# A change to a kernel

A Trainium2 kernel in Tile for eight cores. Each change is traced through the code before it is run; then its result is given, and at the end why.

## The reference

~~~python
import numpy as np
import jax
import jax.numpy as jnp
def _softmax(x, axis=-1):
    return jax.nn.softmax(x, axis=axis)
def _gelu(x):
    return jax.nn.gelu(x, approximate=True)
def _silu(x):
    return jax.nn.silu(x)
def _sigmoid(x):
    return jax.nn.sigmoid(x)
def _layernorm(x, axis=-1, eps=1e-05):
    m = jnp.mean(x, axis=axis, keepdims=True)
    v = jnp.var(x, axis=axis, keepdims=True)
    return (x - m) / jnp.sqrt(v + eps)
def _scatter_add(tgt, idx, src, axis=0):
    return tgt.at[idx].add(src)
def _segment_sum(src, seg, n):
    return jax.ops.segment_sum(src, seg, n)
kernel_name = 'mk_macaron_d1_jaxref_r8_658e68'
def setup_float32(seed: int=0):
    np.random.seed(seed)
    _w = jnp.asarray
    def _L0_attn_setup():
        import jax, jax.numpy as jnp
        import numpy as np
        D_MODEL = 128
        N_HEADS = 16
        HEAD_DIM = D_MODEL // N_HEADS
        SCALE = HEAD_DIM ** (-0.5)
        def apply_rotary(x):
            seq_len = x.shape[-2]
            freqs = 10000.0 ** (jnp.arange(0, HEAD_DIM, 2.0, dtype=jnp.float32) / HEAD_DIM)
            t = jnp.arange(seq_len, dtype=jnp.float32)
            angles = t[:, None] * freqs[None, :]
            sin = jnp.sin(angles)[None, None]
            cos = jnp.cos(angles)[None, None]
            x1, x2 = (x[..., ::2], x[..., 1::2])
            return jnp.concatenate([x1 * cos - x2 * sin, x2 * cos + x1 * sin], axis=-1)
        key = jax.random.key(0)
        ks = jax.random.split(key, 5)
        B, T = (2, 256)
        std = D_MODEL ** (-0.5)
        return {'x': jax.random.normal(ks[0], (B, T, D_MODEL), dtype=jnp.float32), 'qkv_w': jax.random.normal(ks[1], (D_MODEL, 3 * D_MODEL), dtype=jnp.float32) * std, 'qkv_b': jnp.zeros((3 * D_MODEL,), dtype=jnp.float32), 'out_w': jax.random.normal(ks[2], (D_MODEL, D_MODEL), dtype=jnp.float32) * std, 'out_b': jnp.zeros((D_MODEL,), dtype=jnp.float32)}
    _L0_attn_in = _L0_attn_setup()
    def _L0_ffn_setup():
        import jax, jax.numpy as jnp
        import numpy as np
        B, T, C = (4, 256, 128)
        E, F, K = (8, 256, 2)
        key = jax.random.key(0)
        k0, k1, k2, k3 = jax.random.split(key, 4)
        s = lambda d: 1.0 / np.sqrt(d)
        x = jax.random.normal(k0, (B, T, C), dtype=jnp.float32)
        Wr = jax.random.normal(k1, (E, C), dtype=jnp.float32) * s(C)
        W1 = jax.random.normal(k2, (E, 2 * F, C), dtype=jnp.float32) * s(C)
        W2 = jax.random.normal(k3, (E, C, F), dtype=jnp.float32) * s(F)
        return {'x': x, 'Wr': Wr, 'W1': W1, 'W2': W2}
    _L0_ffn_in = _L0_ffn_setup()
    _d = {'L0_attn_x': _L0_attn_in['x'], 'L0_attn_qkv_w': _L0_attn_in['qkv_w'], 'L0_attn_qkv_b': _L0_attn_in['qkv_b'], 'L0_attn_out_w': _L0_attn_in['out_w'], 'L0_attn_out_b': _L0_attn_in['out_b'], 'L0_ffn_Wr': _L0_ffn_in['Wr'], 'L0_ffn_W1': _L0_ffn_in['W1'], 'L0_ffn_W2': _L0_ffn_in['W2']}
    _x0 = _d['L0_attn_x']
    _d['L0_attn_x'] = jax.random.normal(jax.random.fold_in(jax.random.key(0), 1), (4, 1024, 128), dtype=_x0.dtype)
    del _x0
    return _d
def reference_float32(L0_attn_x, L0_attn_qkv_w, L0_attn_qkv_b, L0_attn_out_w, L0_attn_out_b, L0_ffn_Wr, L0_ffn_W1, L0_ffn_W2):
    def _L0_attn_ref(x, qkv_w, qkv_b, out_w, out_b):
        import jax, jax.numpy as jnp
        import numpy as np
        D_MODEL = 128
        N_HEADS = 16
        HEAD_DIM = D_MODEL // N_HEADS
        SCALE = HEAD_DIM ** (-0.5)
        def apply_rotary(x):
            seq_len = x.shape[-2]
            freqs = 10000.0 ** (jnp.arange(0, HEAD_DIM, 2.0, dtype=jnp.float32) / HEAD_DIM)
            t = jnp.arange(seq_len, dtype=jnp.float32)
            angles = t[:, None] * freqs[None, :]
            sin = jnp.sin(angles)[None, None]
            cos = jnp.cos(angles)[None, None]
            x1, x2 = (x[..., ::2], x[..., 1::2])
            return jnp.concatenate([x1 * cos - x2 * sin, x2 * cos + x1 * sin], axis=-1)
        B, T, D = x.shape
        qkv = x @ qkv_w + qkv_b
        q, k, v = jnp.split(qkv, 3, axis=-1)
        def to_heads(a):
            return a.reshape(B, T, N_HEADS, HEAD_DIM).transpose(0, 2, 1, 3)
        q, k, v = (to_heads(q), to_heads(k), to_heads(v))
        q = apply_rotary(q)
        k = apply_rotary(k)
        scores = jnp.einsum('bhqd,bhkd->bhqk', q, k) * SCALE
        weights = jax.nn.softmax(scores, axis=-1)
        attn = jnp.einsum('bhqk,bhkd->bhqd', weights, v)
        attn = attn.transpose(0, 2, 1, 3).reshape(B, T, D)
        return attn @ out_w + out_b
    def _L0_ffn_ref(x, Wr, W1, W2):
        import jax, jax.numpy as jnp
        import numpy as np
        B, T, C = (4, 256, 128)
        E, F, K = (8, 256, 2)
        Bb, Tt, Cc = x.shape
        flat = x.reshape(-1, Cc)
        N = flat.shape[0]
        logits = flat @ Wr.T
        weights, ids = jax.lax.top_k(logits, K)
        weights = jax.nn.softmax(weights, axis=-1)
        rows = jnp.arange(N)[:, None]
        router_weights = jnp.zeros((N, E), dtype=flat.dtype).at[rows, ids].add(weights)
        h = jnp.einsum('nc,efc->nef', flat, W1)
        val, gate = (h[..., :F], h[..., F:])
        act = val * jax.nn.silu(gate)
        expert_outputs = jnp.einsum('nef,ecf->nec', act, W2)
        out = jnp.einsum('nec,ne->nc', expert_outputs, router_weights)
        return out.reshape(Bb, Tt, Cc)
    x = L0_attn_x
    x = x + 0.5 * _L0_ffn_ref(_layernorm(x, axis=-1), L0_ffn_Wr, L0_ffn_W1, L0_ffn_W2)
    x = x + _L0_attn_ref(_layernorm(x, axis=-1), L0_attn_qkv_w, L0_attn_qkv_b, L0_attn_out_w, L0_attn_out_b)
    x = x + 0.5 * _L0_ffn_ref(_layernorm(x, axis=-1), L0_ffn_Wr, L0_ffn_W1, L0_ffn_W2)
    return x
_drawn_inputs = setup_float32
def setup_float32(seed=0):
    import zlib
    import numpy as np
    out = dict(_drawn_inputs(seed))
    spreads = {'L0_attn_qkv_b': (0.0, 0.1), 'L0_attn_out_b': (0.0, 0.1)}
    factors = {}
    for name, (base, spread) in spreads.items():
        noise = np.random.default_rng([zlib.crc32(name.encode()), seed]).standard_normal(out[name].shape)
        drawn = base * np.exp(spread * noise) if base else spread * noise
        out[name] = jnp.asarray(drawn.astype(out[name].dtype))
    for name, factor in factors.items():
        out[name] = (out[name] * factor).astype(out[name].dtype)
    return out
def setup_inputs():
    return {k: jnp.asarray(v).astype(jnp.bfloat16) for k, v in setup_float32(0).items()}
def reference(**inputs):
    out = reference_float32(**{k: v.astype(jnp.float32) for k, v in inputs.items()})
    return jax.tree.map(lambda v: v.astype(jnp.bfloat16), out)
~~~

## The kernel

This version passes the check below. Parts that the changes do not touch are left out, as marked.

~~~python
from contextlib import ExitStack
import numpy as np
import ml_dtypes
import concourse.bass as bass
import concourse.tile as tile
from concourse import mybir
from concourse.mybir import EngineType
from concourse.libnrt import (
    TRN2_NUM_CORES_PER_NODE,
    PhysicalAddress,
    get_dma_mask_from_physical,
    logical_to_physical_core_id,
)
from concourse.kernels.custom_comms.operand import DstId, remote_transfer
AF = mybir.ActivationFunctionType
ALU = mybir.AluOpType
BF = mybir.dt.bfloat16
F32 = mybir.dt.float32
I32 = mybir.dt.int32
NODE = TRN2_NUM_CORES_PER_NODE
GROUP = [list(range(8))]
SCALE = 8.0 ** -0.5
SAFE = 64.0
def input_shard_spec():
    return {"L0_attn_x": (("core_a", "core_b"), "hbm", None)}
def host_consts():
# ... lines 27 to 32 left out
    for half in range(2):
        tok = half * 512 + (4 * np.arange(128)[None, :] + np.arange(4)[:, None]).reshape(-1)
        for p in range(128):
            s, i = (p % 8) // 4, p % 4
            tab[half, p, 0] = cos[tok, i]
            tab[half, p, 1] = sin[tok, i] * (-1.0 if s == 0 else 1.0)
    ident = np.eye(128).astype(ml_dtypes.bfloat16)
    mask = np.zeros((128, 16), f32)
    for p in range(128):
        mask[p, p // 8] = 1.0
    return tab, ident, mask
def phys_of(arm, rank):
    first = arm.logical - arm.logical % 8
    return logical_to_physical_core_id(first + rank, arm.node_id_4, trn_type="TRN2")
def kernel(tc, ins, outs):
# ... lines 48 to 54 left out
    tab_d = nc.inline_tensor(tab_np, name="ropetab")
    ident_d = nc.inline_tensor(ident_np, name="ident")
    mask_d = nc.inline_tensor(mask_np, name="hmask")
    pid = nc.sync.partition_id()
# ... lines 59 to 63 left out
    QG = [(0, 0), (0, 1), (1, 0), (1, 1)]
    OG = [(0, 1), (1, 2), (3, 1)]
    with ExitStack() as st:
        cp = st.enter_context(tc.sbuf_pool(name="const", bufs=1))
        wp = st.enter_context(tc.sbuf_pool(name="work", bufs=2))
        cur = {}
        last_sil = []
        def psum_phase(a, b):
# ... lines 72 to 79 left out
            for tags in (a, b):
                for tag, bufs in tags.items():
                    if tag in "gc":
                        cur[tag][0].tile([128, 512], F32, name=tag, bufs=bufs)
        def slot(tag, shape, dt):
            tag = cur["map"].get(tag, tag)
            pool, bufs = cur[tag]
            return pool.tile(shape, dt, name=tag, bufs=bufs)
        def order(after, before):
            tc.add_manual_dep(
                after.ins, before.ins.name, mybir.DependencyInfo(mybir.DependencyClass.NoSync, mybir.DependencyReason.DATA)
            )
        def drain(gen):
            while True:
                try:
                    next(gen)
                except StopIteration as end:
                    return end.value
        yp = st.enter_context(tc.psum_pool(name="yp", bufs=1, reuse_waits="tile"))
        psum_phase({"g": 2, "c": 2}, {"v": 2})
        xb = cp.tile([128, 4, 128], BF, name="xb")
        nc.sync.dma_start(out=xb[:], in_=x[0].rearrange("(p t) c -> p t c", t=4))
        ident = cp.tile([128, 128], BF, name="ident")
        nc.scalar.dma_start(out=ident[:], in_=ident_d[:, :])
        wrn = cp.tile([8, 128], BF, name="wrn")
        nc.scalar.dma_start(out=wrn[:], in_=wr[:, :])
        w1T = [cp.tile([128, 2, 2, 2, 128], BF, name=f"w1T{k}") for k in range(4)]
        w2T = [cp.tile([128, 8, 128], BF, name=f"w2T{b}") for b in range(2)]
        w1f = w1.rearrange("e f c -> (e f) c")
        w2f = w2.rearrange("e c f -> (e c) f")
        def load_w1(k):
            nc.sync.dma_start_transpose(
                out=w1T[k][:].rearrange("p e v b f -> p (e v b f)"), in_=w1f[k * 1024 : (k + 1) * 1024, :]
            )
        def load_w2(b):
            nc.sync.dma_start_transpose(out=w2T[b][:].rearrange("p e c -> p (e c)"), in_=w2f[:, b * 128 : (b + 1) * 128])
# ... lines 116 to 121 left out
        Qm = [cp.tile([128, 16, 256], BF, name=f"Qm{g}") for g in range(2)]
        for g in range(2):
            nc.gpsimd.memset(Qm[g][:].bitcast(F32), 0.0)
        wqkv = cp.tile([128, 384], BF, name="wqkv")
        nc.gpsimd.dma_start(out=wqkv[:], in_=qkv_w[:, :])
        brow = cp.tile([1, 512], BF, name="brow")
        nc.gpsimd.dma_start(out=brow[:, 0:384], in_=qkv_b[None, :])
        nc.gpsimd.dma_start(out=brow[:, 384:512], in_=out_b[None, :])
        tab = cp.tile([128, 2, 512], F32, name="tab")
        nc.sync.dma_start(out=tab[:], in_=tab_d[bass.ds(pid % 2, 1), :, :, :].rearrange("o p a n -> p (o a) n"))
        bvc = cp.tile([128, 1], BF, name="bvc")
        nc.sync.dma_start(out=bvc[:], in_=qkv_b[256:384].rearrange("(p o) -> p o", o=1))
        hmask = cp.tile([128, 16], F32, name="hmask")
        nc.gpsimd.dma_start(out=hmask[:], in_=mask_d[:, :])
        wo = cp.tile([128, 128], BF, name="wo")
        nc.gpsimd.dma_start(out=wo[:], in_=out_w[:, :])
        def w1s(e, v, b):
            return w1T[e // 2][:, e % 2, v, b, :]
        def w2s(e, b):
            return w2T[b][:, e, :]
        epst = cp.tile([128, 1], F32, name="epst")
        nc.vector.memset(epst[:], 1e-5)
        mhalf = cp.tile([128, 4], F32, name="mhalf")
        nc.vector.memset(mhalf[:], -0.5)
        onec = cp.tile([128, 1], BF, name="onec")
        nc.vector.memset(onec[:], 1.0)
        ones = cp.tile([1, 128], BF, name="ones")
        nc.vector.memset(ones[:], 1.0)
        zeros = cp.tile([128, 512], BF, name="zeros")
        nc.vector.memset(zeros[:], 0.0)
        wrT = cp.tile([128, 8], BF, name="wrT")
        x1 = [cp.tile([128, 2, 128], F32, name=f"x1_{g}") for g in range(2)]
        x2 = [cp.tile([128, 1, 128], F32, name=f"x2_{q}") for q in range(4)]
        res = [cp.tile([128, nt, 128], BF, name=f"res{o}") for o, (_, nt) in enumerate(OG)]
        gath = [cp.tile([128, 8, nt * 128], BF, name=f"gath{o}") for o, (_, nt) in enumerate(OG)]
        KT = [[cp.tile([128, 256], BF, name=f"KT{s}{g}") for g in range(2)] for s in range(2)]
        VA = [[cp.tile([128, 2, 16, 9], BF, name=f"VA{s}{g}") for g in range(2)] for s in range(2)]
        o_n = [cp.tile([128, 1, 128], BF, name=f"o_n{q}") for q in range(4)]
        for g in range(2):
            nc.gpsimd.memset(VA[0][g][:], 1.0)
        identq = cp.tile([128, 2, 128], BF, name="identq")
        def warm(k, tag, after=None, n=256):
            w = yp.tile([128, n], F32, name=tag)
            for _ in range(k):
                mm = nc.tensor.matmul(w[:], lhsT=zeros[:, 0:128], rhs=zeros[:, 0:n], start=True, stop=True)
                if after is not None:
                    order(mm, after)
            return mm
        def act_table(func, after):
            d = wp.tile([1, 1], F32, name="dummy")
            cur["table"] = nc.scalar.activation(d[:], after, func)
            return cur["table"]
        def rsqrt(var, nt, how, table=AF.Silu, after=None):
            r = wp.tile([128, nt], F32, name="rs_r")
            if how == "act":
                cur["sqrt"] = sq = nc.scalar.activation(r[:], var, AF.Sqrt, bias=epst[:], scale=1.0)
                if after is not None:
                    order(sq, after)
                act_table(table, r[0:1, 0:1])
                r2 = wp.tile([128, nt], F32, name="rs_r2")
                nc.vector.reciprocal(out=r2[:], in_=r[:])
                return r2
            cur["pow"] = nc.gpsimd.tensor_tensor(out=r[:], in0=var, in1=mhalf[:, 0:nt], op=ALU.pow)
            return r
        stats_pow = []
        for i in range(6):
            st_ = cp.tile([128, 2, 9], F32, name=f"stats_pow{i}")
# ... lines 189 to 191 left out
        def layernorm_T(*args, **kw):
            return drain(layernorm_gen(*args, **kw))
        def layernorm_gen(src, nt, name, how, table=AF.Silu, after=None, keep=None):
            eps_stats = how == "pow"
            stats = stats_pow.pop(0) if eps_stats else wp.tile([128, nt, 6], F32, name="stats")
            width = 9 if eps_stats else 6
            mv = wp.tile([128, nt, 2], F32, name="mv")
# ... lines 199 to 211 left out
            for g in range(nt // w):
                xn = wp.tile([128, w, 128], BF, name="xn")
                pt = slot("c", [128, w * 128], BF)
                for i in range(w):
                    t = w * g + i
# ... lines 217 to 219 left out
                    )
                    tr = nc.tensor.transpose(pt[:, i * 128 : (i + 1) * 128], xn[:, i, :], ident[:])
                    cur["firsttr" if i == 0 else "tr"] = tr
                    cur["tr3"] = tr
                    if "score" in cur:
                        order(tr, cur["score"])
                xnT = keep or wp.tile([128, w * 128], BF, name=f"xnT{name}", bufs=2)
                cur["xnT"] = nc.vector.tensor_copy(out=xnT[:], in_=pt[:])
                outs_.append(xnT)
            return outs_
        def router(xnTs, nt, dtype=BF):
            lg = slot("c", [128, nt, 8], F32)
            for t in range(nt):
                cur["lg"] = nc.tensor.matmul(
                    lg[:, t, :], lhsT=xnTs[t // 2][:, (t % 2) * 128 : (t % 2) * 128 + 128], rhs=wrT[:], start=True, stop=True
                )
            if "score" in cur:
                order(cur["lg"], cur["score"])
            top = wp.tile([128, nt, 8], F32, name="top")
            for t in range(nt):
                nc.vector.max(out=top[:, t, :], in_=lg[:, t, :])
            ssum = wp.tile([128, nt], F32, name="ssum")
            nc.vector.tensor_add(out=ssum[:], in0=top[:, :, 0], in1=top[:, :, 1])
            th = wp.tile([128, nt, 8], F32, name="th")
# ... lines 244 to 248 left out
            mask = wp.tile([128, nt, 8], F32, name="mask")
# ... lines 250 to 255 left out
            rw = wp.tile([128, nt, 8], dtype, name="rw" if dtype == BF else "rwf", bufs=3)
            cur["rw"] = nc.vector.scalar_tensor_tensor(out=rw[:], in0=th[:], scalar=1.0, in1=mask[:], op0=ALU.add, op1=ALU.mult)
            if dtype == F32:
                cur["rwf"] = cur["rw"]
                rb = wp.tile([128, nt, 8], BF, name="rwb16")
# ... lines 261 to 263 left out
        def start_y(nt, resid, ytag):
            n = nt * 128
            y = yp.tile([128, nt, 128], F32, name=ytag)
            if resid is not None:
                cur["ystart"] = nc.tensor.matmul(y[:], lhsT=ident[:], rhs=resid, start=True, stop=False, skip_group_check=True)
            else:
                cur["ystart"] = nc.tensor.matmul(
                    y[:].rearrange("p t c -> p (t c)"), lhsT=zeros[:, 0:128], rhs=zeros[:, 0:n], start=True, stop=False,
                    skip_group_check=True,
                )
            return y
        def scale_x(xnT, nt, rw, native, path, rtag, k, name="xs", after=None, keep=None):
            n = nt * 128
            epk = 512 // n
            xs = keep or wp.tile([128, epk, n], BF, name=f"{name}{k}")
            rwb = slot(rtag, [128, epk, n], F32)
            for i in range(epk):
                e = epk * k + i
                for t in range(nt):
                    mm = nc.tensor.matmul(
                        rwb[:, i, t * 128 : (t + 1) * 128], lhsT=rw(t, e).to_broadcast([128, 128]),
                        rhs=identq[:, 0 if native else 1, :], start=True, stop=True,
                    )
                    if after is not None:
                        order(mm, after)
            xb2 = xnT[:, None, :].to_broadcast([128, epk, n])
            if path == "dve":
                nc.vector.tensor_tensor(out=xs[:], in0=rwb[:], in1=xb2, op=ALU.mult)
            else:
                rws = wp.tile([128, epk, n], BF, name="rws", bufs=4)
# ... lines 294 to 299 left out
        def gate_group(xnT, nt, g, name, after=None, tag="g"):
            epg, n = 2 // nt, nt * 128
            gp = slot(tag, [128, epg, 2, n], F32)
            for i in range(epg):
                for b in range(2):
                    cur["gate"] = mm = nc.tensor.matmul(
                        gp[:, i, b, :], lhsT=w1s(epg * g + i, 1, b), rhs=xnT[:], start=True, stop=True
                    )
                    if after is not None:
                        order(mm, after)
            sil = wp.tile([128, epg, 2, n], BF, name=f"{name}{g}", bufs=1)
            last_sil.append(nc.scalar.activation(sil[:], gp[:], AF.Silu))
            return sil
        def val_group(xs, nt, g, sil, path, spare=None, after=None):
            epg, n = 2 // nt, nt * 128
            epk = 4 // nt
            vp = yp.tile([128, epg, 2, n], F32, name=spare) if spare == "y" else slot(spare or "v", [128, epg, 2, n], F32)
# ... lines 317 to 322 left out
            act = wp.tile([128, epg, 2, n], BF, name="actg", bufs=8)
            if path == "dve":
                cur["act"] = nc.vector.tensor_mul(out=act[:], in0=vp[:], in1=sil[:])
            else:
                vs = wp.tile([128, epg, 2, n], BF, name="vs", bufs=8)
# ... lines 328 to 330 left out
            return act
        def down_group(y, nt, g, act, last=False, after=None):
            epg = 2 // nt
            for i in range(epg):
                e = epg * g + i
                for b in range(2):
                    for t in range(nt):
                        cur["down"] = nc.tensor.matmul(
                            y[:, t, :], lhsT=act[:, i, b, t * 128 : (t + 1) * 128], rhs=w2s(e, b),
                            start=False, stop=(last and b == 1), skip_group_check=True,
                        )
                        if after is not None:
                            order(cur["down"], after)
        def ffn_units(xnT, nt, xs, y):
            n = nt * 128
            epk = 512 // n
            def hidden(e, bs):
# ... lines 348 to 353 left out
                act = wp.tile([128, nb, n], BF, name="act", bufs=4)
                sil = wp.tile([128, nb, n], BF, name="sil", bufs=4)
                tg = wp.tile([128, nb, n], F32, name="tg", bufs=4)
# ... lines 357 to 360 left out
            def down(e, bs, act):
                for i, b in enumerate(bs):
                    for t in range(nt):
                        nc.tensor.matmul(
                            y[:, t, :], lhsT=act[:, i, t * 128 : (t + 1) * 128], rhs=w2s(e, b),
                            start=False, stop=(e == 7 and b == 1), skip_group_check=True,
                        )
            return hidden, down
        def ffn_bg(xnT, nt, rw, ytag, box):
            nk = 2 * nt
            xs = []
            for k in range(2):
                xs.append(scale_x(xnT, nt, rw, False, "dve", "m", k))
                yield
            y = start_y(nt, None, ytag)
            hidden, down = ffn_units(xnT, nt, xs, y)
            prev = []
            for u in range(16 // (3 - nt)):
# ... lines 379 to 383 left out
                if u in (1, 5) and len(xs) < nk:
                    xs.append(scale_x(xnT, nt, rw, False, "dve", "m", len(xs)))
                    yield
            for p in prev:
# ... lines 388 to 390 left out
        wab = cp.tile([128, 2, 2, 16, 2, 4], BF, name="wab")
        bab = cp.tile([128, 4], F32, name="bab")
        browp = cp.tile([1, 2, 2, 16, 2, 4], BF, name="browp")
        def prep_qkv():
            for j in range(2):
                src = wqkv[:, 128 * j : 128 * j + 128].rearrange("c (h i s) -> c h s i", i=4, s=2)
                nc.gpsimd.tensor_copy(out=wab[:, j, 0], in_=src)
                for s in range(2):
                    nc.gpsimd.tensor_copy(out=wab[:, j, 1, :, s, :], in_=src[:, :, 1 - s, :])
        def prep_brow(after):
            for j in range(2):
                src = brow[:, 128 * j : 128 * j + 128].rearrange("c (h i s) -> c h s i", i=4, s=2)
                order(nc.gpsimd.tensor_copy(out=browp[:, j, 0], in_=src), after)
                for s in range(2):
                    order(nc.gpsimd.tensor_copy(out=browp[:, j, 1, :, s, :], in_=src[:, :, 1 - s, :]), after)
        def prep_bias():
            pb = slot("c", [128, 4], F32)
            for j in range(4):
                mm = nc.tensor.matmul(
                    pb[:, j : j + 1], lhsT=browp[:, j // 2, j % 2].rearrange("c h s i -> c (h s i)"), rhs=ones[0:1, 0:1],
                    start=True, stop=True,
                )
                order(mm, pe["last"])
            return nc.vector.tensor_copy(out=bab[:], in_=pb[:])
        bb = cp.tile([128, 128], F32, name="bb")
        def prep_out_bias():
            pb = slot("c", [128, 128], F32)
            for k, (lhsT, rhs) in enumerate([(bvc[:].to_broadcast([128, 128]), wo[:]), (ones[:], brow[:, 384:512])]):
                mm = nc.tensor.matmul(pb[:], lhsT=lhsT, rhs=rhs, start=(k == 0), stop=(k == 1))
                order(mm, pe["last"])
            cur["bb"] = nc.scalar.copy(out=bb[:], in_=pb[:])
        def residual(grp, y):
            cur["x1"] = nc.vector.tensor_tensor(
                out=x1[grp][:], in0=y[:], in1=bb[:, None, :].to_broadcast([128, 2, 128]), op=ALU.add
            )
        qrs = [cp.tile([128, 256], BF, name=f"qr{g}") for g in range(2)]
        def mask_q(grp, heads):
            for h in heads:
                cur["masked"] = nc.vector.tensor_scalar(
                    out=Qm[grp][:, h, :], in0=qrs[grp][:], scalar1=hmask[:, h : h + 1], scalar2=None, op0=ALU.mult
                )
        def spread_q(grp, heads):
            for h in heads:
                nc.sync.dma_start(out=Qm[grp][8 * h : 8 * h + 8, h, :], in_=qrs[grp][8 * h : 8 * h + 8, :])
        def qkv(grp, y):
# ... lines 436 to 444 left out
            def values():
                vps = slot("c", [128, 2, 128], F32)
                for t in range(2):
                    cur["vmm"] = nc.tensor.matmul(
                        vps[:, t, :], lhsT=layer[:, t * 128 : (t + 1) * 128], rhs=wqkv[:, 256:384], start=True, stop=True
                    )
                copy = nc.scalar.copy if grp == 0 else nc.vector.tensor_copy
                cur["va"] = copy(out=VA[0][grp][:, :, :, 0:8], in_=vps[:].rearrange("p t (h d) -> p t h d", d=8))
            for j in (1, 0):
# ... lines 454 to 459 left out
                for k in range(2):
                    tt = wp.tile([128, 256], F32, name=f"ab{k}")
# ... lines 462 to 507 left out
        def collect(grps):
            return tc.collective(
                replica_groups=GROUP, shared_outs=[gath[o][:] for o in grps], sems=len(grps), alternate_barrier_sems=True
            )
# ... lines 512 to 519 left out
                use = sum(1 << b for b in bits[:8])
                cc.remote_dma_fused([
                    remote_transfer(
                        dst_ids=[DstId(rid=pa.rid, pnc=pa.pnc)], dma_engine_mask=use, remote_sem=sem.sem,
                        src=res[grp][:].rearrange("p t c -> p (t c)"), dst=gt[:, r, :],
                    )
                ])
                if r == 0:
                    cc.wait_inc(sem, 64, acquire=[gt[:]])
        accs = {}
        def start_acc(q, nt):
            acc = yp.tile([128, nt, 16, 9], F32, name="a")
            mm = nc.tensor.matmul(
                acc[:].rearrange("p q h d -> p (q h d)"), lhsT=zeros[:, 0:128], rhs=zeros[:, 0 : nt * 144],
                start=True, stop=False, skip_group_check=True,
            )
            order(mm, cur["score"])
            for t in range(nt):
                accs[q + t] = (acc, t)
        def attn_chunks(q, nt, blocks):
            return [(q, nt, kts, h, 8 // len(kts) // nt, last) for (kts, last) in blocks for h in range(0, 16, 8 // len(kts) // nt)]
        def scores(ch):
            q, nt, kts, h, nh, last = ch
            grp, t0 = QG[q]
            n = nt * 128
            sp = slot("s", [128, len(kts), nh, n], F32)
            for k, (s, kg, kt) in enumerate(kts):
                cur["score"] = nc.tensor.matmul(
                    sp[:, k, :, :], lhsT=KT[s][kg][:, kt * 128 : kt * 128 + 128],
                    rhs=Qm[grp][:, h : h + nh, t0 * 128 : t0 * 128 + n], start=True, stop=True,
                )
            return sp
        def expo(sp):
            p = wp.tile([128, 1024], BF, name="p", bufs=4)
            cur["exp"] = nc.scalar.activation(p[:], sp[:].rearrange("p k i n -> p (k i n)"), AF.Exp, scale=SCALE)
            return p
        def pv(ch, p):
            q, nt, kts, h0, nh, last = ch
            for i in range(nh):
                h = h0 + i
                for k, (s, kg, kt) in enumerate(kts):
                    for qt in range(nt):
                        c = ((nh * k + i) * nt + qt) * 128
                        cur["pv"] = nc.tensor.matmul(
                            accs[q + qt][0][:, accs[q + qt][1], h, :], lhsT=p[:, c : c + 128],
                            rhs=VA[s][kg][:, kt, h, :], start=False, stop=(last and k == len(kts) - 1), skip_group_check=True,
                        )
        normed = set()
        def normalise(q):
            normed.add(q)
            acc, t = accs[q]
            a = acc[:, t]
            rc = wp.tile([128, 16], F32, name="rc")
            nc.vector.reciprocal(out=rc[:], in_=a[:, :, 8])
            last = nc.vector.tensor_mul(
                out=o_n[q][:].rearrange("p q (h d) -> p (q h) d", d=8), in0=a[:, :, 0:8],
                in1=rc[:, :, None].to_broadcast([128, 16, 8]),
            )
            return last
        def run_attention(chunks, gens, before, after):
            ss = {0: scores(chunks[0]), 1: scores(chunks[1])}
            for i, ch in enumerate(chunks):
                if ch[0] not in accs:
                    start_acc(ch[0], ch[1])
                before.get(i, lambda: None)()
                p = expo(ss.pop(i))
                if i + 2 < len(chunks):
                    ss[i + 2] = scores(chunks[i + 2])
                for gen in gens(i):
                    next(gen, None)
                pv(ch, p)
                after.get(i, lambda ss: None)(ss)
            return p
        def out_proj(q):
            drain(out_proj_gen(q))
        def out_proj_gen(q):
            grp, t0 = QG[q]
            nt = 1
            pt = slot("c", [128, nt * 128], BF)
            for t in range(nt):
                order(nc.tensor.transpose(pt[:, t * 128 : (t + 1) * 128], o_n[q][:, t, :], ident[:]), cur["score"])
            oT = wp.tile([128, nt * 128], BF, name="oT")
            nc.vector.tensor_copy(out=oT[:], in_=pt[:])
            yield
            if q < 2:
                yield
            ap = slot("c", [128, nt, 128], F32)
            for t in range(nt):
                cur["proj"] = nc.tensor.matmul(
                    ap[:, t, :], lhsT=oT[:, t * 128 : (t + 1) * 128], rhs=wo[:], start=True, stop=True, skip_group_check=True
                )
            order(cur["proj"], cur["score"])
            nc.vector.tensor_add(out=x2[q][:], in0=ap[:], in1=x1[grp][:, t0 : t0 + nt, :])
        xnT_keep = {q: cp.tile([128, 128], BF, name=f"xnT_keep{q}") for q in (1, 2)}
        xs_keep = {q: [cp.tile([128, 4, 128], BF, name=f"xs_keep{q}{k}") for k in range(2)] for q in (1, 2)}
        vs_keep = {q: [cp.tile([128, 2, 2, 128], BF, name=f"vs_keep{q}{g}") for g in range(4)] for q in (1, 2)}
        x2_keep = cp.tile([128, 2, 128], F32, name="x2_keep")
        ident32 = cp.tile([128, 128], F32, name="ident32")
        def front_half(q, keep, box):
            nt = 1
            while q not in normed:
                yield
            if q < 2:
                yield
            yield from out_proj_gen(q)
            (xnT,) = yield from layernorm_gen(lambda t: x2[q][:, t, :], nt, "3", "pow", keep=xnT_keep[q] if keep else None)
            yield
            yield
            rw = router([xnT], nt)
            rwf = lambda t, e: rw[:, t, e : e + 1]
            box.extend([xnT, rwf])
            yield
            yield
            if keep:
                nc.gpsimd.tensor_copy(out=x2_keep[:, q - 1, :], in_=x2[q][:, 0, :])
                for k in range(2):
                    scale_x(xnT, nt, rwf, True, "dve", "m", k, keep=xs_keep[q][k])
                    yield
                for g in range(4):
                    vp = slot("m", [128, 2, 2, 128], F32)
                    for i in range(2):
                        for b in range(2):
                            e = 2 * g + i
                            nc.tensor.matmul(
                                vp[:, i, b, :], lhsT=w1s(e, 0, b), rhs=xs_keep[q][e // 4][:, e % 4, :], start=True, stop=True
                            )
                    nc.vector.tensor_copy(out=vs_keep[q][g][:], in_=vp[:])
                    yield
        done = []
        def back(q, ytag, ys):
            box = []
            yield from front_half(q, False, box)
            while q > len(done):
                yield
            yield from ffn_bg(box[0], 1, box[1], ytag, ys)
        def add_res(o, q, y, t=0):
            return nc.vector.tensor_add(out=res[o][:, t : t + 1, :], in0=y, in1=x2[q][:])
        flag = cp.tile([1, 1], I32, name="flag")
        def check_scores():
            bd = cp.tile([128, 16, 8], BF, name="bd")
            first = nc.vector.tensor_copy(out=bd[:], in_=hmask[:, :, None].to_broadcast([128, 16, 8]))
            order(first, cur["qr"])
            am = cp.tile([128, 6], F32, name="am")
            for i, src in enumerate([KT[0][0], KT[0][1], KT[1][0], KT[1][1], qrs[0], qrs[1]]):
                red = nc.vector.tensor_reduce(
                    out=am[:, i : i + 1], in_=src[:], axis=mybir.AxisListType.X, op=ALU.max, apply_absolute_value=True
                )
                order(red, cur["qr"])
                yield
            mx = cp.tile([128, 2], F32, name="mx")
            nc.vector.tensor_reduce(out=mx[:, 0:1], in_=am[:, 0:4], axis=mybir.AxisListType.X, op=ALU.max)
            nc.vector.tensor_reduce(out=mx[:, 1:2], in_=am[:, 4:6], axis=mybir.AxisListType.X, op=ALU.max)
            sq = cp.tile([128, 2], BF, name="sq")
            nc.vector.tensor_mul(out=sq[:], in0=mx[:], in1=mx[:])
            yield
            nrm = slot("m", [128, 2], F32)
            nc.tensor.matmul(nrm[:], lhsT=bd[:].rearrange("p h d -> p (h d)"), rhs=sq[:], start=True, stop=True)
            nr = cp.tile([128, 2], F32, name="nr")
            nc.vector.tensor_copy(out=nr[:], in_=nrm[:])
            ok = cp.tile([128, 1], BF, name="ok")
            nc.vector.tensor_scalar(
# ... lines 681 to 687 left out
        o_max = [cp.tile([128, 32, 8], BF, name=f"o_max{g}") for g in range(2)]
        def attention_with_max():
            keys = [(s_, kg) for s_ in range(2) for kg in range(2)]
            for g in range(2):
                qv = Qm[g][:].rearrange("p h (t n) -> p (h t) n", t=2)
                with tc.For_i(0, 32) as i:
# ... lines 694 to 696 left out
                    m2 = wp.tile([128, 2], F32, name="half_max")
# ... lines 698 to 701 left out
                    m = wp.tile([128, 1], F32, name="row_max")
                    nc.vector.tensor_reduce(out=m[:], in_=m2[:], axis=mybir.AxisListType.X, op=ALU.max)
                    nm = wp.tile([128, 1], F32, name="neg_max")
                    nc.vector.tensor_scalar(out=nm[:], in0=m[:], scalar1=-SCALE, scalar2=None, op0=ALU.mult)
                    p = wp.tile([128, 2, 512], BF, name="p_max")
                    for j in range(2):
                        nc.scalar.activation(p[:, j, :], sp[j][:], AF.Exp, bias=nm[:], scale=SCALE)
                    pf = p[:].rearrange("p i n -> p (i n)")
                    pt = slot("m", [128, 1024], BF)
                    for k in range(8):
                        nc.tensor.transpose(pt[:, k * 128 : k * 128 + 128], pf[:, k * 128 : k * 128 + 128], ident[:])
                    pT = wp.tile([128, 1024], BF, name="pT")
                    nc.vector.tensor_copy(out=pT[:], in_=pt[:])
                    acc = yp.tile([128, 9], F32, name="y")
                    for k in range(8):
                        s_, kg = keys[k // 2]
                        nc.tensor.matmul(
                            acc[:], lhsT=pT[:, k * 128 : k * 128 + 128],
                            rhs=VA[s_][kg][:, k % 2, bass.ds(h, 1), :].rearrange("p o d -> p (o d)"),
                            start=(k == 0), stop=(k == 7), skip_group_check=True,
                        )
                    rc = wp.tile([128, 1], F32, name="rc_max")
# ... lines 724 to 729 left out
        def guard(ss):
            nc.gpsimd.tensor_copy(out=ident32[:], in_=ident[:])
            safe = nc.values_load(flag[0:1, 0:1], engines=engines, min_val=0, max_val=128)
            with tc.If(safe < 128, preferred_fallthrough_block=False):
                attention_with_max()
                for g in range(2):
                    for t in range(2):
                        oc = wp.tile([128, 128], BF, name="oc")
# ... lines 738 to 740 left out
                        )
                        pt = slot("m", [128, 128], BF)
                        nc.tensor.transpose(pt[:], oc[:], ident[:])
                        oT = wp.tile([128, 128], BF, name="oT_max")
                        nc.vector.tensor_copy(out=oT[:], in_=pt[:])
                        ap = slot("m", [128, 128], F32)
                        nc.tensor.matmul(ap[:], lhsT=oT[:], rhs=wo[:], start=True, stop=True)
# ... lines 748 to 760 left out
        for i in range(2):
            scaled_ident = nc.vector.tensor_scalar(
                out=identq[:, i, :], in0=ident[:], scalar1=0.25 / (1 + i), scalar2=None, op0=ALU.mult
            )
            order(scaled_ident, cur["xnT"])
        pt = slot("c", [128, 8], BF)
        nc.tensor.transpose(pt[:], wrn[:], ident[0:8, 0:8])
        nc.vector.tensor_copy(out=wrT[:], in_=pt[:])
        plain1 = [[xn1[g][:, None, :].to_broadcast([128, 2, 256])] * 4 for g in range(2)]
        pe = {"last": None}
        acts, sils = [{}, {}], [{}, {}]
        def gates(grp, g):
            sils[grp][g] = gate_group(xn1[grp], 2, g, "silAB"[0:3] + "AB"[grp], pe["last"])
            pe["last"] = cur["gate"]
        def vals(grp, g, path, spare=None):
            acts[grp][g] = val_group(plain1[grp], 2, g, sils[grp][g], path, spare, pe["last"])
            pe["last"] = cur["val"]
        def pair_downs(hs, e0, tag, after):
            ye = slot(tag, [128, 2, 2, 128], F32)
            for i in range(2):
                for t in range(2):
                    for b in range(2):
                        cur["down"] = nc.tensor.matmul(
                            ye[:, i, t, :], lhsT=hs[i](b, t), rhs=w2s(e0 + i, b), start=(b == 0), stop=(b == 1),
                            skip_group_check=True,
                        )
                        order(cur["down"], after)
            return ye
        def native(act):
            return [lambda b, t, i=i: act[i][:, 0, b, t * 128 : (t + 1) * 128] for i in range(2)]
        def rw_pair(grp, e0, n):
            return rw1[:, 2 * grp : 2 * grp + 2, e0 : e0 + n].rearrange("p t e -> p e t")[:, :, :, None].to_broadcast([128, n, 2, 128])
        def scale_dve(ye, grp, k, i0=0, n=2):
            ys = wp.tile([128, n, 2, 128], BF, name=f"ys{grp}{k}{i0}", bufs=1)
            cur["ys"] = nc.vector.tensor_tensor(out=ys[:], in0=ye[:, i0 : i0 + n], in1=rw_pair(grp, 2 * k + i0, n), op=ALU.mult)
            cur["ysap"] = ys[:]
            return [ys[:, i] for i in range(n)]
        def scale_act(ye, grp, k, i0=0, n=2):
            res_ = []
            for i in range(i0, i0 + n):
                ys = wp.tile([128, 2, 128], BF, name=f"ysa{grp}{k}{i}", bufs=1)
                for t in range(2):
                    e = 2 * k + i
                    nc.scalar.activation(ys[:, t, :], ye[:, i, t, :], AF.Copy, scale=rwf1[:, 2 * grp + t, e : e + 1])
                res_.append(ys[:])
            return res_
        def combine1(y, yss, tanh, last, after):
            for j, ys in enumerate(yss):
                cur["comb"] = nc.tensor.matmul(
                    y[:], lhsT=identq[:, 1 if tanh else 0, :], rhs=ys, start=False, stop=(last and j == len(yss) - 1),
                    skip_group_check=True,
                )
                order(cur["comb"], after)
# ... lines 814 to 816 left out
        rwf1 = cp.tile([128, 4, 8], F32, name="rwf1")
        nc.vector.tensor_copy(out=rwf1[:], in_=rw1[:])
        ye, ysl = {}, []
        def downsA(k):
            ye[k] = pair_downs(native([acts[0][2 * k], acts[0][2 * k + 1]]), 2 * k, "ccvv"[k], pe["last"])
            pe["last"] = cur["down"]
        def valsA(g):
            vals(0, g, "pool" if g in (1, 3) else "dve", "y" if g in (2, 5) else None)
            if g == 3:
                prep_brow(cur["act"])
                return cur["vs"]
# ... lines 828 to 834 left out
        yA = start_y(2, xb[:, 0:2, :], "a")
        order(cur["ystart"], pe["last"])
        for k in range(4):
            downsA(k)
        ysl = [scale_act(ye[0], 0, 0), scale_dve(ye[1], 0, 1), scale_act(ye[2], 0, 2), scale_dve(ye[3], 0, 3)]
        def combineA(k):
            combine1(yA, ysl[k], False, k == 3, pe["last"])
            pe["last"] = cur["comb"]
        combineA(0)
# ... lines 844 to 860 left out
        for g in (4, 5):
            gates(1, g)
        drain(qkv(0, yA))
        exchange(0)
        order(cur["firsttr"], pe["last"])
# ... lines 866 to 886 left out
            order(cur["ys"], masked)
        pair_sum = wp.tile([128, 2, 2, 128], BF, name="pair_sum", bufs=1)
        nc.gpsimd.tensor_tensor(out=pair_sum[:], in0=ysB[0], in1=ysB[1], op=ALU.add)
        def front1():
            yB = yp.tile([128, 2, 128], F32, name="y")
            for g in range(4, 8):
                pe["last"] = cur["score"]
                vals(1, g, "dve", "m")
                yield
            ye = pair_downs(native([acts[1][4], acts[1][5]]), 4, "m", cur["score"])
            scale_dve(ye, 1, 2)
            both = wp.tile([128, 2, 2, 128], BF, name="both", bufs=1)
            nc.vector.tensor_tensor(out=both[:], in0=pair_sum[:], in1=cur["ysap"], op=ALU.add)
            yield
            ye = pair_downs(native([acts[1][6], acts[1][7]]), 6, "m", cur["score"])
            ys = scale_dve(ye, 1, 3)
            yield
            order(
                nc.tensor.matmul(yB[:], lhsT=ident[:], rhs=xb[:, 2:4, :], start=True, stop=False, skip_group_check=True),
                cur["score"],
            )
            combine1(yB, [both[:, i] for i in range(2)], False, False, cur["score"])
            yield
            combine1(yB, ys, False, True, cur["score"])
            yield
            yield from qkv(1, yB)
            exchange(1)
            yield
        def kts(*blocks):
            return [(s, kg, kt) for s, kg in blocks for kt in range(2)]
        psum_phase({"s": 2}, {"m": 2})
        cur["map"] = {"c": "m", "v": "m"}
        every = [(kts((0, 0), (0, 1)), False), (kts((1, 0), (1, 1)), True)]
        chunks = attn_chunks(0, 2, [(kts((0, 0)), False), (kts((1, 0)), False)])
        nF = len(chunks)
        chunks += attn_chunks(0, 1, [(kts((0, 1)), False), (kts((1, 1)), True)])
        chunks += attn_chunks(1, 1, [(kts((0, 1), (1, 1)), True)])
        for q in (2, 3):
            chunks += attn_chunks(q, 1, every)
        bg, chk = front1(), check_scores()
        def later(q):
            box = []
            yield from back(q, "y", box)
            add_res(0, q, box[0][:])
            with collect([0]) as cc:
                gather(cc, 0, cc.sems[0])
            done.append(q)
        kept = []
        def last_kept():
            yield from front_half(2, True, [])
            kept.append(2)
        b0, b1, b2 = later(0), front_half(1, True, []), last_kept()
        def gens(i):
            if i < nF - 2:
                return [bg]
            if i < nF + 8:
                return [chk, chk]
            active = [b0, b1, b2] if i % 2 or i > nF + 40 or i < nF + 22 else [b0, b2]
            return active if i < nF + 44 or i == nF + 47 or not kept else active + [keep_warm()]
        def keep_warm():
            w = slot("m", [128, 256], F32)
            for _ in range(2):
                nc.tensor.matmul(w[:], lhsT=zeros[:, 0:128], rhs=zeros[:, 0:256], start=True, stop=True)
            yield
        def check(ss):
            drain(chk)
            guard(ss)
        p = run_attention(
            chunks, gens, {nF - 2: lambda: drain(bg)},
            {nF + 5: check, **{i: (lambda ss, q=q: normalise(q)) for q, i in enumerate((nF + 7, nF + 15, nF + 31))}},
        )
        for b in (b0, b1, b2):
            drain(b)
        order(act_table(AF.Silu, epst[0:1, 0:1]), cur["exp"])
        normalise(3)
        psum_phase({"g": 2, "c": 2}, {"v": 2})
        last_pv = cur["pv"]
        order_T = [(2, 0), (2, 1), (1, 0), (1, 1), (2, 2), (2, 3), (1, 2), (1, 3)]
        cur["gate"] = last_pv
        silT = [gate_group(xnT_keep[q], 1, g, f"silT{q}", cur["gate"]) for q, g in order_T[:2]]
        out_proj(3)
        cur["gate"] = cur["proj"]
        yT = yp.tile([128, 2, 128], F32, name="y")
        cur["ystart"] = nc.tensor.matmul(yT[:], lhsT=ident32[:], rhs=x2_keep[:], start=True, stop=False, skip_group_check=True)
        order(cur["ystart"], cur["proj"])
        for n in range(2, 8):
            q, g = order_T[n]
            silT.append(gate_group(xnT_keep[q], 1, g, f"silT{q}", cur["gate"], "ggvvggvv"[n]))
            if n == 6:
                gate6 = cur["gate"]
        last_gate = cur["gate"]
        (xnT,) = layernorm_T(lambda t: x2[3][:, t, :], 1, "3", "pow")
        var3, pow3 = cur["var"], cur["pow"]
        actT = []
        for n, (q, g) in enumerate(order_T):
            act = wp.tile([128, 1, 2, 2, 128], BF, name=f"actT{n}")[:, 0]
            eng = nc.gpsimd if n in (0, 3) else nc.vector
            m = eng.tensor_mul(out=act[:], in0=vs_keep[q][g][:], in1=silT[n][:])
            if n in (1, 2):
                order(m, var3)
                order(cur["xn"], m)
            elif n == 3:
                order(m, pow3)
            elif n == 0:
                order(pow3, m)
            elif n == 4:
                order(m, cur["xn"])
                order(cur["xnT"], m)
            else:
                order(m, cur["xnT"])
            actT.append(act)
        lastT = m
        def down_t(n, after, last=False):
            q, g = order_T[n]
            down_group(yT[:, q - 1 : q, :], 1, g, actT[n], last, after)
        down_t(0, gate6)
        order(cur["tr3"], cur["down"])
        order(cur["tr3"], last_gate)
        for n in (1, 2):
            down_t(n, cur["tr3"])
        down_t(4, cur["down"])
        sil = [gate_group(xnT, 1, 0, "silC", cur["down"])]
        rw, rw16 = router([xnT], 1, F32)
        order(cur["lg"], cur["gate"])
        down_t(3, cur["lg"])
        sil.append(gate_group(xnT, 1, 1, "silC", cur["down"]))
        y = yp.tile([128, 128], F32, name="a")
        yE = {}
        plain = [xnT[:, None, :].to_broadcast([128, 4, 128])] * 2
        def combine(g):
            for e in (2 * g, 2 * g + 1):
                mm = nc.tensor.matmul(
                    y[:], lhsT=ident[:], rhs=ysb[g][:, e % 2, :], start=(e == 0), stop=(e == 5), skip_group_check=True
                )
                order(mm, cur["down"])
            cur["comb"] = mm
        ysb = [wp.tile([128, 2, 128], BF, name=f"ysb{g}") for g in range(4)]
        acts, mul = {}, {}
        def val_c(g, xs=plain, after=None):
            acts[g] = val_group(xs, 1, g, sil[g], "pool" if g == 1 else "dve", None, after)
            mul[g] = cur["act"]
        last_mask, rw_ops = cur["mask"], (cur["rwf"], cur["rw"])
        val_c(0, plain, cur["gate"])
        val_c(1, plain, cur["val"])
        down_t(5, cur["val"])
        sil.append(gate_group(xnT, 1, 2, "silC", cur["down"]))
        order(last_sil[-1], cur["vs"])
        down_t(6, cur["gate"])
        order(lastT, last_mask)
        for m in rw_ops:
            order(m, lastT)
            order(mul[0], m)
        rwb = slot("c", [128, 2, 128], F32)
        xs3 = wp.tile([128, 4, 128], BF, name="xs3")
        for i in range(2):
            rwmm = nc.tensor.matmul(
                rwb[:, i, :], lhsT=rw16[:, 0, 6 + i : 7 + i].to_broadcast([128, 128]), rhs=ident[:], start=True, stop=True
            )
            order(rwmm, cur["down"])
        sil.append(gate_group(xnT, 1, 3, "silC", rwmm))
        down_t(7, cur["gate"], True)
        scaled = nc.vector.tensor_tensor(
            out=xs3[:, 2:4, :], in0=rwb[:], in1=xnT[:, None, :].to_broadcast([128, 2, 128]), op=ALU.mult
        )
        val_c(2, plain, cur["down"])
        res1 = nc.scalar.copy(out=res[1][:], in_=yT[:])
        order(res1, last_sil[-1])
        cc = st.enter_context(collect([1, 2]))
        gather(cc, 1, cc.sems[0])
        def down_c(g):
            yE[g] = slot("ccg"[g], [128, 2, 128], F32)
            for i in range(2):
                for b in range(2):
                    mm = nc.tensor.matmul(
                        yE[g][:, i, :], lhsT=acts[g][:, i, b, :], rhs=w2s(2 * g + i, b), start=(b == 0), stop=(b == 1),
                        skip_group_check=True,
                    )
                    order(mm, cur["val"] if g == 0 else cur["down"])
            cur["down"] = mm
            if g == 2:
                ys = nc.vector.tensor_tensor(
# ... lines 1068 to 1079 left out
        for i in range(2):
            for b in range(2):
                cur["down"] = nc.tensor.matmul(
                    y[:], lhsT=acts[3][:, i, b, :], rhs=w2s(6 + i, b), start=False, stop=False, skip_group_check=True
                )
        combine(1)
# ... lines 1086 to 1090 left out
        with tc.If(pid == 0):
            for o, (q, nt) in enumerate(OG):
                store = nc.sync.dma_start(out=ov[:, :, q * 128 : (q + nt) * 128], in_=gath[o][:])
                if o == 1:
                    tc.add_manual_dep(
# ... lines 1096 to 1098 left out
~~~

## The check

Each version is built for the chip and then run in the instruction-level simulator with its race detector on. The run must end, and the outputs must be finite and agree with the reference within bounds. A version can fail by a data race, a semaphore race, a deadlock, NaN or inf, wrong values, a read of memory that it has not written, or a refusal by the build. The simulator fills memory that was never written with NaN and refuses most reads of bytes that still belong to an earlier tile. Tile gives a tile its slot at its first write; tiles of one tag take their slots in the order in which the code first writes them, while other ready work may be reordered; a deadlock over slots is found when the kernel is built.

## Change 1, to the kernel above

~~~diff
--- before.py
+++ after.py
@@ -597,7 +597,8 @@
             nt = 1
             pt = slot("c", [128, nt * 128], BF)
             for t in range(nt):
-                order(nc.tensor.transpose(pt[:, t * 128 : (t + 1) * 128], o_n[q][:, t, :], ident[:]), cur["score"])
+                cur["otr"] = nc.tensor.transpose(pt[:, t * 128 : (t + 1) * 128], o_n[q][:, t, :], ident[:])
+                order(cur["otr"], cur["score"])
             oT = wp.tile([128, nt * 128], BF, name="oT")
             nc.vector.tensor_copy(out=oT[:], in_=pt[:])
             yield
@@ -964,11 +965,21 @@
         order_T = [(2, 0), (2, 1), (1, 0), (1, 1), (2, 2), (2, 3), (1, 2), (1, 3)]
         cur["gate"] = last_pv
         silT = [gate_group(xnT_keep[q], 1, g, f"silT{q}", cur["gate"]) for q, g in order_T[:2]]
-        out_proj(3)
+        yT = yp.tile([128, 2, 128], F32, name="y")
+        def start_yT(i, after):
+            mm = nc.tensor.matmul(
+                yT[:, i, :], lhsT=ident32[:], rhs=x2_keep[:, i, :], start=True, stop=False, skip_group_check=True
+            )
+            order(mm, after)
+            return mm
+        proj3 = out_proj_gen(3)
+        ystart = start_yT(0, cur["gate"])
+        next(proj3)
+        order(cur["otr"], ystart)
+        ystart = start_yT(1, cur["otr"])
+        drain(proj3)
+        order(cur["proj"], ystart)
         cur["gate"] = cur["proj"]
-        yT = yp.tile([128, 2, 128], F32, name="y")
-        cur["ystart"] = nc.tensor.matmul(yT[:], lhsT=ident32[:], rhs=x2_keep[:], start=True, stop=False, skip_group_check=True)
-        order(cur["ystart"], cur["proj"])
         for n in range(2, 8):
             q, g = order_T[n]
             silT.append(gate_group(xnT_keep[q], 1, g, f"silT{q}", cur["gate"], "ggvvggvv"[n]))
~~~

### Trace

1. The hunks in order.
 - In `out_proj_gen`, the transpose is bound to `cur["otr"]`. Its edge to `cur["score"]` stays. It touches the PSUM tile `pt` of tag "c" and no shape changes.
 - After the first two `gate_group` calls of the tail, `out_proj(3)` is replaced by a hand-driven generator `proj3`.
 - The allocation of `yT` (pool `yp`, tag "y", `[128, 2, 128]` F32) moves up, ahead of `out_proj_gen(3)`.
 - The single matmul that started `yT` over all 256 columns becomes two, `start_yT(0, ...)` and `start_yT(1, ...)`, each over 128 columns and each with `start=True, stop=False`.
 - New NoSync edges are gate → start 0 → `otr` → start 1 → `proj`. The old edge `proj` → start goes, and `cur["ystart"]` is no longer set here.

2. Is `cur["otr"]` the right instruction when it is used? `out_proj_gen` for q = 0, 1, 2 ran inside `front_half`, and those generators are finished by `for b in (b0, b1, b2): drain(b)`. Then `proj3 = out_proj_gen(3)` only creates a generator. `next(proj3)` runs its body through `order(cur["otr"], cur["score"])`, allocates `oT`, issues the copy and stops at the first `yield`. So `cur["otr"]` is the transpose of q = 3 when `order(cur["otr"], ystart)` reads it. `nt = 1` gives one transpose, so no second one is missed.

3. Does `drain(proj3)` finish the rest? After the first `yield`, `if q < 2: yield` is false for q = 3. The code then allocates `ap`, issues one matmul stored in `cur["proj"]`, and issues the `tensor_add` into `x2[3]`. `StopIteration` ends `drain`. `cur["proj"]` is therefore fresh for both `order(cur["proj"], ystart)` and `cur["gate"] = cur["proj"]`.

4. Do the new edges form a cycle? On TensorE the chain is gate group 1, start 0, `otr`, start 1, `proj`, then gate groups 2 to 7. `otr` needs `o_n[3]` from `normalise(3)` on VectorE, which needs the `pv` matmuls, all earlier. `proj` needs `oT`, whose copy needs `otr`. Start 0 and start 1 need only `ident32`, `x2_keep` and the slot. No arrow points backward.

5. Can the earlier first write of tag "y" block? `yp` has `bufs=1`, so `yT` waits for the previous holder of the tag. The latest user is the background `y` of `later(0)`, started by `start_y(nt, None, ytag)` and read by `add_res(0, q, box[0][:])`. The `b0` generator is drained before the tail, so that reader is in the code before `yT`. It is a VectorE add on the finished `y` and `x2[0]`, and depends on nothing in the tail. The tag's order of first writes is unchanged. Tag "c" still gets `pt` and then `ap`. No slot cycle appears here; the inside of `psum_phase` is not printed, but no allocation from its tags moved relative to another.

6. Who writes the operands? `ident32` comes from `nc.gpsimd.tensor_copy(out=ident32[:], in_=ident[:])` in `guard`. `x2_keep[:, q - 1, :]` is written for q = 1 and q = 2 under `if keep:` in `front_half`, run by `b1` and `b2`, both drained. All are F32 in SBUF. `ident32[:]` is `[128, 128]`, `x2_keep[:, i, :]` is `[128, 128]`, and the output `yT[:, i, :]` is 128 fp32 = 512 bytes inside one bank. The operands are legal.

7. Now the accumulate state of the bank. `yT` takes 2 × 128 × 4 = 1024 bytes per partition, so both halves lie in one 2 KiB bank: half 0 in bytes 0 to 511 and half 1 in bytes 512 to 1023. The output has 128 partitions, so all four quadrants are written. What does the second `start=True` do to half 0? The Trainium skill's page on PSUM states that a matmul with the first flag clears the written-bits, not the data, over the whole bank holding its output and over the quadrants it writes, whichever bytes it writes itself. By hand:
 - Start 0: the bits of the whole bank are cleared; columns 0 to 127 receive `x2_keep[:, 0, :]` and their bits are set.
 - Start 1: the bits of the whole bank are cleared again, columns 0 to 127 included; columns 128 to 255 receive `x2_keep[:, 1, :]` and their bits are set.
 - State: half 0 holds the residual of q = 1 with bits clear; half 1 holds the residual of q = 2 with bits set.

8. Could some matmul into half 0 come between the two starts and change this? The accumulations are `down_t(n, ...)`, which call `down_group(yT[:, q - 1 : q, :], 1, g, actT[n], ...)`. `down_t(0, gate6)` comes after gate 6, which follows `cur["gate"] = cur["proj"]`, and `proj` follows start 1. The later ones are chained behind it through `tr3`, `cur["down"]`, `cur["lg"]`, `cur["val"]` and gates. So every accumulation follows start 1. Start 1 also follows start 0 through `otr`, and matmuls run in program order.

9. First accumulations with numbers.
 - n = 0 is (q 2, g 0) and writes `yT[:, 1:2, :]`, bits set: it adds, correctly.
 - n = 1 is (2, 1), likewise.
 - n = 2 is (1, 0) and writes `yT[:, 0:1, :]`. Its first matmul, i = 0 and b = 0, has `start=False` and finds clear bits. It overwrites 128 columns and sets their bits. The residual is gone.
 - The following matmuls of n = 2 add, and so do n = 3, 6 and 7, the other q = 1 groups.
 - n = 7, issued last, only adds the stop flag, which has no observable effect.
 The final half 0 is the halved expert sum without `x2` of q = 1. Half 1 is right.

10. Does anything add that residual later? `res1 = nc.scalar.copy(out=res[1][:], in_=yT[:])` takes `yT` as it is. `OG[1]` is `(1, 2)`, token tiles 1 and 2, and `gather(cc, 1, cc.sems[0])` sends them. `x2_keep` is read nowhere else in the printed code. `skip_group_check=True` on these matmuls asks for no group check, and the skill says that such a mistake raises no error on the chip.

11. Does the kernel elsewhere open two starts in one bank safely, as a test of this reading? `pair_downs` uses `start=(b == 0)` per (i, t), but each group ends with b = 1 before the next start, so its bits no longer matter. `start_acc` and `start_y` open a bank that is to be accumulated in pieces with one matmul over all its columns. The removed `yT` start did the same; the new pair alone leaves a group open across another start.

12. Is there a NaN, a race or a read of unwritten bytes before this? Half 0 was written before it is overwritten, all values are finite, and the PSUM writes to `yT` come from one engine in order. The remaining edits only reorder TensorE work.

13. Weighing: scheduling, slots and operands close. The second `start=True` certainly clears the bits of half 0 on every schedule, and n = 2 then overwrites the residual. The loss is the whole `x2` of one token tile in four on each core, values of order one or more, far beyond rounding. The forecast is finite but wrong values.

Verdict before the run: it gives wrong values (chance of passing: 4 in 100).

### Result

The version gave wrong values.

~~~text
AssertionError: relative error 4.719726e-01 > 2e-2
assert 0.47197262371862264 < 0.02
~~~

## Trying a fix

Steps 7 and 9 found this fault: `start_yT(1, ...)` clears the bits of half 0, so `down_t(2, ...)` overwrites the q = 1 residual. The error 0.47197262371862264 against 0.02 fits one of four token tiles losing `x2`. One start flag per bank must remain, on the first matmul.

~~~diff
--- before.py
+++ after.py
@@ -969,5 +969,5 @@
         def start_yT(i, after):
             mm = nc.tensor.matmul(
-                yT[:, i, :], lhsT=ident32[:], rhs=x2_keep[:, i, :], start=True, stop=False, skip_group_check=True
+                yT[:, i, :], lhsT=ident32[:], rhs=x2_keep[:, i, :], start=(i == 0), stop=False, skip_group_check=True
             )
             order(mm, after)
~~~

The first start clears the whole bank's bits and sets those of half 0. The second matmul finds clear bits in half 1, overwrites and sets them, and leaves half 0 alone. The edges through `otr` keep that order. The new risk is that a matmul without the start flag is taken as a read of the unwritten half; the simulator follows the bits, so this weighs little. No slot or space total changes. Chance of passing: 92 in 100.

The patched version passed the check.

The run confirms that one start flag, on the first of the two matmuls, is enough; the patched version was not run on a chip. It cures the fault and gives up nothing: both starts, the early `yT` and the edges through `cur["otr"]` stay. The try's "One start flag per bank must remain" is too wide: `pair_downs` sets `start=(b == 0)` four times in one bank, safely, because each group ends before the next starts.

## Why change 1 failed

The rule comes from the Trainium skill's PSUM page: a matmul with the first flag clears the written-bits of the whole bank on its quadrants, and a later one without the flag overwrites where the bit is clear. Before the change, one matmul over `yT[:]` started both halves, so no second clear occurred.

On a chip the same harm follows: the skill gives this as measured on trn2, with wrong numbers and no error.

The trace in hindsight. The forecast was right, and steps 7 and 9 decided it. Step 13's "values of order one or more" was an estimate without a calculation; the failing run bears out only that the loss is large. The repaired run settles the doubts of steps 4 to 6: with the same edges, earlier allocation and operands, the patched version passed. Step 5 left the inside of `psum_phase` unseen; that the version was built and ran to its end shows that no slot cycle arose there.

To carry over. When one start matmul is split into several over columns of the same PSUM bank and quadrants, check that only the first one issued carries the start flag while the earlier columns still await accumulation.
